# A change to a kernel

A Trainium2 kernel in raw Bass. Each change is traced through the code before it is run; then its result is given, and at the end why.

## The inputs

From the reference program:

~~~python
kernel_name = 'mk_conv_seq_d2_conv_nchw128_r2_345388'
~~~

The reference program's inputs, by name, type and shape:

~~~text
x: float32 [8, 64, 64, 64]
L0_conv_gn_g: float32 [64]
L0_conv_gn_b: float32 [64]
L0_conv_ciw: float32 [64, 64]
L0_conv_cib: float32 [64]
L0_conv_pe: float32 [1000, 64]
L0_conv_ln1g: float32 [64]
L0_conv_ln1b: float32 [64]
L0_conv_wq: float32 [64, 64]
L0_conv_bq: float32 [64]
L0_conv_wk: float32 [64, 64]
L0_conv_bk: float32 [64]
L0_conv_wv: float32 [64, 64]
L0_conv_bv: float32 [64]
L0_conv_win: float32 [192, 64]
L0_conv_bin_: float32 [192]
L0_conv_wout: float32 [64, 64]
L0_conv_bout: float32 [64]
L0_conv_ln2g: float32 [64]
L0_conv_ln2b: float32 [64]
L0_conv_w1: float32 [128, 64]
L0_conv_b1: float32 [128]
L0_conv_w2: float32 [128, 64]
L0_conv_b2: float32 [128]
L0_conv_w3: float32 [64, 128]
L0_conv_b3: float32 [64]
L0_conv_cow: float32 [64, 64]
L0_conv_cob: float32 [64]
L1_conv_w1: float32 [64, 64, 3, 3]
L1_conv_b1: float32 [64]
L1_conv_w2: float32 [64, 64, 3, 3]
L1_conv_b2: float32 [64]
~~~

## The kernel

This version passes the check below. Parts that the changes do not touch are left out, as marked.

~~~python
import concourse.bass as bass
from concourse import mybir
from contextlib import ExitStack
B, C, HW = 8, 64, 64
HEADS = 8
HD = C // HEADS
HID = 2 * C
PIX = HW * HW
TILE = 2 * HW
TILES = PIX // TILE
PAIRS = B // 2
P = 2 * C
SLOTS = HW // 2 + 1
PADW = HW + 2
STEPS = 3
H_STEP = 1.0 / 3.0
TAPS = 3
PRODS = 4
DUO = HW // 2
POOL_I = 3
F32, F32R = mybir.dt.float32, mybir.dt.float32r
ALU, ACT, AX = mybir.AluOpType, mybir.ActivationFunctionType, mybir.AxisListType
K_ID, K_CEN, K_MEAN, K_GRP, K_END = 0, P, 2 * P, 3 * P, 4 * P
def wait(eng, sem, n):
    if isinstance(n, int) and n <= 0:
        return
    eng.wait_ge(sem, n)
def setup_weights(nc, d, top):
    with ExitStack() as ctx:
        def sb(name, shape, dt=F32):
            return ctx.enter_context(nc.sbuf_tensor(name, shape, dt))
        def ps(name, shape):
            return ctx.enter_context(nc.psum_tensor(name, shape, F32))
        def sem(name):
            return ctx.enter_context(nc.semaphore(name))
# ... lines 36 to 81 left out
        GN_G, GN_B, LN1G, LN1B, BQ, BK, BV, CIB, B3, LN2B = range(10)
        ident, center = top["consts"][:, K_ID:K_ID + P], top["consts"][:, K_CEN:K_CEN + P]
        group = sb("group", [P, P])
        def twice(name):
            rows, width = d[name].shape
            return d[name].unsqueeze(1).broadcast_to([rows, 2, width])
        def column(name):
            return d[name].rearrange("(n a) -> n a", a=1)
# ... lines 90 to 113 left out
        def x_pair(p):
            return d["x"][2 * p:2 * p + 2].rearrange("b c h w -> (b c) (h w)")
        blocks = [(ky, a, b, slot) for ky in range(TAPS) for a in range(2) for b in range(2) for slot in range(2)
                  if 2 * slot + a - b == ky]
        BLOCKS = len(blocks)
# ... lines 119 to 138 left out
        def conv_weights_pool(pool, k):
# ... lines 140 to 143 left out
            pool.wait_ge(convf_out, BLOCKS * (k + 1))
            pool.tensor_tensor(outer[:, :, :], convf[:, :, 0, :], convf[:, :, 2, :], ALU.add).then_inc(outer_done, 1)
            pool.wait_ge(outer_done, k + 1)
            for j, op in ((2, ALU.add), (3, ALU.subtract)):
                pool.tensor_tensor(convu[:, :, j, :], outer[:, :, :], convf[:, :, 1, :], op).then_inc(sides_done, 1)
            pool.wait_ge(whi_done, k + 1)
            pool.tensor_tensor(top["cwl"][k][:, :, :, :], convu[:, :, :, :], top["cwh"][k][:, :, :, :].bitcast(F32),
                               ALU.subtract).then_inc(wlo_done, 1)
        @block.vector
        def _(dve):
            n = [0]
            def link(ins, name=None):
                n[0] += 1
                ins.then_inc(dve_done, 1)
                dve.wait_ge(dve_done, n[0])
                if name:
                    at[name] = n[0]
# ... lines 161 to 173 left out
            def low_weights(i):
                dve.wait_ge(wcat_act, i + 1)
                link(dve.scalar_tensor_tensor(top["wcat_lo"][0:C, i, :], wall[:, :], ga[:, i:i + 1],
                                              top["wcat_hi"][0:C, i, :].bitcast(F32), ALU.mult, ALU.subtract))
# ... lines 178 to 248 left out
            link(dve.tensor_copy(beta[:, 0, :], pt[1][0:B, 0:4 * C]))
            link(dve.tensor_tensor(beta[:, 1, :], pt[1][0:B, 0:4 * C], beta[:, 0, :].bitcast(F32), ALU.subtract), "beta")
            for i in range(4, B):
                low_weights(i)
        @block.sync
        def _(sp):
            for dst, src in core[0::2]:
                sp.dma_start(dst, src).then_inc(core_loaded, 16)
            for p in range(PAIRS):
                sp.dma_start(xst[:, PIX * p:PIX * (p + 1)], x_pair(p)).then_inc(xin[p], 16)
            sp.dma_start(top["xt"][:, :, :], d["x"].rearrange("b c h w -> c b (h w)")[:, :, 0:TILE])\
                .then_inc(top["xt_in"], 16)
            sp.wait_ge(dve_done, at["beta"])
            for part, weights in enumerate((top["wcat_hi"], top["wcat_lo"])):
                sp.dma_start(weights[C:C + 1, :, :].bitcast(F32), beta[:, part, :].bitcast(F32)).then_inc(beta_moved, 16)
            sp.wait_ge(beta_moved, 32)
        @block.scalar
        def _(act):
            for dst, src in core[1::2]:
                act.dma_start(dst, src).then_inc(core_loaded, 16)
            act.wait_ge(taps_loaded, 16 * len(taps))
            for k in range(2):
                conv_weights_act(act, k)
            act.wait_ge(dve_done, at["ga"])
            for i in range(B):
                act.activation(top["wcat_hi"][0:C, i, :], wall[:, :], ACT.Identity, scale=ga[:, i:i + 1])\
                    .then_inc(wcat_act, 1)
        @block.gpsimd
        def _(pool):
            for dst, src in taps:
                pool.dma_start(dst, src).then_inc(taps_loaded, 16)
            for dst, src in rest:
                pool.dma_start(dst, src).then_inc(rest_loaded, 16)
            for k in range(2):
                conv_weights_pool(pool, k)
            pool.wait_ge(dve_done, at["gvar"])
            pool.tensor_tensor(ga[:, :], gvar[:, :], gexp[:, :], ALU.pow).then_inc(rs_ready, 1)
        @block.tensor
        def _(pe):
            def need(name):
                pe.wait_ge(dve_done, at[name])
            pe.wait_ge(core_loaded, all_core)
            for t in range(3):
                m = pe.transpose(pt[0][0:C, C * t:C * (t + 1)], win[:, t, :], ident[0:C, 0:C])
            m.then_inc(pe_done, 1)
            pe.transpose(pt[1][:, 0:C], wout2[:, :, :].rearrange("p a b -> p (a b)"), ident[0:C, 0:C])
            pe.transpose(pt[1][0:C, 2 * C:2 * C + B], pen[:, :], ident[0:B, 0:B])
            pe.transpose(pt[1][:, C:2 * C], cow2[:, :, :].rearrange("p a b -> p (a b)"),
                         ident[0:C, 0:C]).then_inc(pe_done, 1)
            pe.transpose(pt[2][:, 0:HID], w1n[:, :, :].rearrange("p a b -> p (a b)"), ident)
            pe.transpose(pt[2][:, HID:2 * HID], w2n[:, :, :].rearrange("p a b -> p (a b)"),
                         ident).then_inc(pe_done, 1)
            need("wiT")
            for t in range(3):
# ... lines 303 to 320 left out
            for k in range(2):
                pe.wait_ge(cw2_done, 2 * (k + 1))
                wait(pe, convf_out, BLOCKS * k)
                for ky in range(TAPS):
                    for kx in range(TAPS):
                        m = pe.transpose(pt[3 + ky][:, C * kx:C * (kx + 1)],
                                         cw2[:, TAPS * ky + kx, :, :].rearrange("p a b -> p (a b)"), ident[0:C, 0:C])
                m.then_inc(taps_mm, 1)
            need("means")
# ... lines 330 to 338 left out
            need("cvec")
            pe.matmul(pt[1][0:B, 0:4 * C], cvec[:, :], basis[:, :], start=True, stop=True).then_inc(pe_done, 1)
def attention_block(nc, d, top):
    with ExitStack() as ctx:
        def sb(name, shape, dt=F32):
            return ctx.enter_context(nc.sbuf_tensor(name, shape, dt))
        def ps(name, shape):
            return ctx.enter_context(nc.psum_tensor(name, shape, F32))
        def sem(name):
            return ctx.enter_context(nc.semaphore(name))
        N = PAIRS * TILE
        S = B * B * HEADS
        raw = [sb(f"raw{k}", [P, B, 3 * C]) for k in range(2)]
        qkv = [sb(f"qkv{k}", [P, B, 3 * C]) for k in range(2)]
        xr = [sb(f"xr{k}", [P, B, HW]) for k in range(2)]
        prod1 = sb("prod1", [P, HD, S])
        prod2 = sb("prod2", [P, B, B * C])
        st1 = sb("st1", [P, B, 6])
        tiny = sb("tiny", [P, 4, B])
        rstd1 = sb("rstd1", [P, B])
        rstd2 = sb("rstd2", [P, B])
        var2 = sb("var2", [P, B])
        scoresT = sb("scoresT", [P, 4, P])
        smax = sb("smax", [P, C])
        shifted = sb("shifted", [P, S])
        exps = shifted
        den = smax
        rden = sb("rden", [P, C])
        attn = sb("attn", [P, S])
        z = sb("z", [P, N])
        z1 = [sb(f"z1_{k}", [P, N]) for k in range(2)]
# ... lines 370 to 373 left out
        q_ps = [ps(f"q_ps{k}", [P, 2, 4 * C]) for k in range(2)]
        b2 = ps("b2", [P, 512])
        b3 = ps("b3", [P, 512])
        b4 = ps("b4", [P, 512])
        b5 = ps("b5", [P, 512])
# ... lines 379 to 381 left out
        xhi_done, xlo_done, rows_zeroed = sem("xhi_done"), sem("xlo_done"), sem("rows_zeroed")
        xr_in = [sem("xr_in0"), sem("xr_in1")]
        qkv_mm, scoresT_mm, scores_mm, av_mm = sem("qkv_mm"), sem("scoresT_mm"), sem("scores_mm"), sem("av_mm")
        z1_mm, cen2_mm, g_mm, var2_mm = sem("z1_mm"), sem("cen2_mm"), sem("g_mm"), sem("var2_mm")
        rstd2_mm, a_mm, out_mm = sem("rstd2_mm"), sem("a_mm"), sem("out_mm")
        raw_out, scoresT_out, z_out, z1_out = sem("raw_out"), sem("scoresT_out"), sem("z_out"), sem("z1_out")
        sq2_out, cen2_out, exp_out, gelu_out = sem("sq2_out"), sem("cen2_out"), sem("exp_out"), sem("gelu_out")
        stats_done, tiny_done, smax_done, shift_done = sem("stats_done"), sem("tiny_done"), sem("smax_done"), sem("shift_done")
        den_done, rden_done, qkv_done, p1_dve = sem("den_done"), sem("rden_done"), sem("qkv_done"), sem("p1_dve")
        p2_dve, tn2_done, gated_done, x_done = sem("p2_dve"), sem("tn2_done"), sem("gated_done"), sem("x_done")
        var2_done = sem("var2_done")
        rstd1_done, rstd2_done, attn_done = sem("rstd1_done"), sem("rstd2_done"), sem("attn_done")
        p1_pool, p2_pool = sem("p1_pool"), sem("p2_pool")
        ident, center = top["consts"][:, K_ID:K_ID + P], top["consts"][:, K_CEN:K_CEN + P]
        cmean = top["consts"][:, K_MEAN:K_MEAN + P]
        cols = top["cols"]
        ND, NP = B - POOL_I, POOL_I
        x_flat = d["x"].rearrange("b c h w -> c b (h w)")
        x_rows = d["x"].rearrange("b c h w -> c b h w")
        xs = top["xs"]
        def upto(n):
            return min(n, TILES) if isinstance(n, int) else n
        def p1_product(eng, k, i, es=slice(0, HD)):
            v = qkv[k]
            n = es.stop - es.start
            q = v[:, i, 0:C].rearrange("p (e h) -> p e h", h=HEADS)[:, es].unsqueeze(2).broadcast_to([P, n, B, HEADS])
            kk = v[:, :, C:2 * C].rearrange("p j (e h) -> p e j h", h=HEADS)[:, es]
            out = prod1[:, es, C * i:C * (i + 1)].rearrange("p e (j h) -> p e j h", h=HEADS)
            return eng.tensor_tensor(out, q, kk, ALU.mult)
        def p2_product(eng, k, j):
            a = attn[:, :].rearrange("p (i j h) -> p j i h", i=B, j=B)[:, j].unsqueeze(3).broadcast_to([P, B, HEADS, HD])
            v = qkv[k][:, j, 2 * C:3 * C].rearrange("p (h e) -> p h e", h=HEADS).unsqueeze(1).broadcast_to([P, B, HEADS, HD])
            out = prod2[:, j, :].rearrange("p (i h e) -> p i h e", i=B, h=HEADS)
            return eng.tensor_tensor(out, a, v, ALU.mult)
        def pe_qkv(pe, t, k, g):
            if g % 2 == 0:
                pe.wait_ge(xlo_done, 2 * t + g // 2 + 1)
            wait(pe, raw_out, 4 * t + g - 1)
            for e in range(2):
                for n, (x, w) in enumerate((("xt_hi", "wcat_hi"), ("xt_hi", "wcat_lo"), ("xt_lo", "wcat_hi"))):
                    m = pe.matmul(q_ps[g % 2][:, e, :], top[x][:, 2 * g + e, :], top[w][:, 2 * g + e, :],
                                  start=(n == 0), stop=(n == 2))
            m.then_inc(qkv_mm, 1)
        def pe_scores_t(pe, t):
            wait(pe, p1_dve, (ND + 1) * (t + 1))
            wait(pe, p1_pool, NP * (t + 1))
            wait(pe, tn2_done, t - 2)
            for blk in range(4):
                for e in range(HD):
                    m = pe.matmul(b2[:, P * blk:P * (blk + 1)], prod1[:, e, P * blk:P * (blk + 1)], ident,
                                  start=(e == 0), stop=(e == HD - 1), is_transpose=True)
            m.then_inc(scoresT_mm, 1)
        def pe_scores(pe, t):
            wait(pe, scoresT_out, t + 1)
            wait(pe, shift_done, t)
            wait(pe, gelu_out, 2 * (t - 1))
            for blk in range(4):
                m = pe.transpose(b3[:, P * blk:P * (blk + 1)], scoresT[:, blk, :], ident)
            m.then_inc(scores_mm, 1)
        def pe_av(pe, t):
            wait(pe, p2_dve, ND * (t + 1))
            wait(pe, p2_pool, NP * (t + 1))
            wait(pe, gated_done, 2 * t - 1)
            for p in range(PAIRS):
                for j in range(B):
                    if p == PAIRS - 1 and j == B - 1:
                        wait(pe, x_done, 4 * (t - 1))
                    m = pe.matmul(b4[:, TILE * p:TILE * (p + 1)], prod2[:, j, P * p:P * (p + 1)], ident,
                                  start=(j == 0), stop=(j == B - 1), is_transpose=True)
            m.then_inc(av_mm, 1)
        def pe_z1(pe, t):
            wait(pe, z_out, t + 1)
            wait(pe, gated_done, 2 * t)
            wait(pe, tkeep_out, t + 1)
            pe.matmul(b6[:, :], top["woutT"][:, :], z[:, :], start=True, stop=False)
            for p in range(PAIRS):
                m = pe.matmul(b6[:, TILE * p:TILE * (p + 1)], tkeep[:, 2 * p:2 * p + 2, :], ident,
                              start=False, stop=(p == PAIRS - 1), is_transpose=True)
            m.then_inc(z1_mm, 1)
# ... lines 461 to 463 left out
        def pe_center(pe, t, k):
            wait(pe, z1_out, t + 1)
            pe.matmul(b4[:, :], center, z1[k][:, :], start=True, stop=True).then_inc(cen2_mm, 1)
        def pe_g(pe, t, k, e):
            if e == 1:
                wait(pe, shift_done, upto(t + 2))
            half = slice(C * e, C * e + C)
            pe.matmul((b6, b3)[e][:, :], top["w2T"][half, :], z1[k][half, :], start=True, stop=True).then_inc(g_mm, 1)
        def pe_var2(pe, t):
            wait(pe, sq2_out, t + 1)
            wait(pe, cen2_out, t + 1)
            for p in range(PAIRS):
                m = pe.matmul(b4[:, P * p:P * (p + 1)], sq2[:, TILE * p:TILE * (p + 1)], cmean, start=True, stop=True)
            m.then_inc(var2_mm, 1)
        def pe_rstd2(pe, t):
            wait(pe, rrep_done, t + 1)
            wait(pe, scoresT_out, upto(t + 3))
            for p in range(PAIRS):
                m = pe.transpose(b2[:, TILE * p:TILE * (p + 1)],
                                 rrep[:, 2 * p:2 * p + 2, :].rearrange("p a b -> p (a b)"), ident)
            m.then_inc(rstd2_mm, 1)
        rrep = sb("rrep", [P, B, C])
        rrep_done = sem("rrep_done")
        def pe_a(pe, t, e):
            if e == 0:
                wait(pe, tn2_done, t + 1)
                wait(pe, var2_done, t + 1)
            else:
                wait(pe, gelu_out, 2 * t + 1)
            half = slice(C * e, C * e + C)
            pe.matmul((b4, b6)[e][:, :], top["w1T"][half, :], tn2[half, :], start=True, stop=True).then_inc(a_mm, 1)
        def rows(ap, r):
            return ap.rearrange("p (q r w) -> p r q w", q=PAIRS, r=2)[:, r]
        def out_of(e, r):
            return (b5, b7)[e][C * (1 - r):C * (1 - r) + C, 0:PAIRS * HW]
        def pe_cow(pe, t, k, e):
            if isinstance(t, int):
                wait(pe, x_done, 4 * t)
            half = slice(C * e, C * e + C)
            for r in range(2):
                pe.matmul(out_of(e, r), top["cowT"][half, :], rows(z1[k][half, :], r), start=True, stop=False)
        def pe_out(pe, t, e):
            wait(pe, gated_done, 2 * t + e + 1)
            for r in range(2):
                m = pe.matmul(out_of(e, r), top["w3T"][:, :], rows(gated[e][:, :], r), start=False, stop=True)
            m.then_inc(out_mm, 1)
        def act_xhi(act, t):
            act.wait_ge(xt_in, 16 * (t + 1))
            wait(act, qkv_mm, 4 * t)
            act.activation(top["xt_hi"][0:C, :, :], top["xt"][:, :, :], ACT.Identity).then_inc(xhi_done, 1)
        def pool_xlo(pool, t):
            pool.wait_ge(xhi_done, t + 1)
            wait(pool, xlo_done, 2 * t)
            for half in range(2):
                imgs = slice(half * B // 2, (half + 1) * B // 2)
                pool.tensor_tensor(top["xt_lo"][0:C, imgs, :], top["xt"][:, imgs, :],
                                   top["xt_hi"][0:C, imgs, :].bitcast(F32), ALU.subtract).then_inc(xlo_done, 1)
        def act_raw(act, t, k, g):
            wait(act, qkv_mm, 4 * t + g + 1)
            if g == 0:
                wait(act, tkeep_out, t - 1)
                wait(act, stats_done, B * (t - 1))
                wait(act, qkv_done, B * (t - 1))
            act.activation(traw[k][:, 2 * g:2 * g + 2, :], q_ps[g % 2][:, :, 0:C], ACT.Identity)
            act.activation(raw[k][:, 2 * g:2 * g + 2, :], q_ps[g % 2][:, :, C:4 * C], ACT.Identity)\
                .then_inc(raw_out, 1)
        def act_scores_t(act, t):
            wait(act, scoresT_mm, t + 1)
            wait(act, scores_mm, t)
            act.activation(scoresT[:, :, :].rearrange("p a b -> p (a b)"), b2[:, :], ACT.Identity).then_inc(scoresT_out, 1)
        def act_keep(act, t, k):
            wait(act, raw_out, 4 * (t + 1))
            wait(act, z1_mm, t)
            act.activation(tkeep[:, :, :], traw[k][:, :, :], ACT.Identity).then_inc(tkeep_out, 1)
        def act_z(act, t):
            wait(act, av_mm, t + 1)
            wait(act, z1_mm, t)
            act.activation(z[:, :], b4[:, :], ACT.Identity).then_inc(z_out, 1)
        def act_z1(act, t, k):
            wait(act, z1_mm, t + 1)
            act.activation(z1[k][:, :], b6[:, :], ACT.Identity, bias=cols[:, 1:2]).then_inc(z1_out, 1)
        def act_center(act, t):
            wait(act, cen2_mm, t + 1)
            wait(act, var2_mm, t)
            wait(act, tn2_done, t)
            act.activation(sq2[:, :], b4[:, :], ACT.Square).then_inc(sq2_out, 1)
            act.activation(cen2[:, :], b4[:, :], ACT.Identity).then_inc(cen2_out, 1)
        def act_exp(act, t):
            wait(act, shift_done, t + 1)
            wait(act, attn_done, t)
            wait(act, den_done, t)
            act.activation(exps[:, :], shifted[:, :], ACT.Exp, scale=float(HD) ** -0.5).then_inc(exp_out, 1)
        def act_gelu(act, t, e):
            wait(act, g_mm, 2 * t + e + 1)
            wait(act, gated_done, 2 * t + e - 1)
            act.activation(gel[e][:, :], (b6, b3)[e][:, :], ACT.Gelu, bias=cols[:, 3:4]).then_inc(gelu_out, 1)
        def dve_softmax_max(dve, t):
            wait(dve, scores_mm, t + 1)
            wait(dve, rden_done, t)
            view = b3[:, :].rearrange("p (i j h) -> p i h j", i=B, j=B)
            dve.tensor_reduce(smax[:, :].rearrange("p (i h) -> p i h", i=B), view, AX.X, ALU.max).then_inc(smax_done, 1)
            wait(dve, smax_done, t + 1)
            wait(dve, attn_done, t)
            top_of = smax[:, :].rearrange("p (i h) -> p i h", i=B).unsqueeze(2).broadcast_to([P, B, B, HEADS])
            dve.tensor_tensor(shifted[:, :].rearrange("p (i j h) -> p i j h", i=B, j=B),
                              b3[:, :].rearrange("p (i j h) -> p i j h", i=B, j=B), top_of, ALU.subtract)\
                .then_inc(shift_done, 1)
        def dve_softmax_sum(dve, t):
            wait(dve, exp_out, t + 1)
            wait(dve, rden_done, t)
            dve.tensor_reduce(den[:, :].rearrange("p (i h) -> p i h", i=B),
                              exps[:, :].rearrange("p (i j h) -> p i h j", i=B, j=B), AX.X, ALU.add).then_inc(den_done, 1)
            wait(dve, den_done, t + 1)
            wait(dve, attn_done, t)
            dve.reciprocal(rden[:, :], den[:, :]).then_inc(rden_done, 1)
        def dve_stats(dve, t, k, g):
            wait(dve, raw_out, 4 * t + g + 1)
            if g == 0:
                wait(dve, tiny_done, 5 * t)
            for i in (2 * g, 2 * g + 1):
                dve.bn_stats(st1[:, i, :], traw[k][:, i, :]).then_inc(stats_done, 1)
        def dve_var1(dve, t, step):
            if step == 0:
                wait(dve, stats_done, B * (t + 1))
                wait(dve, rstd1_done, t)
                dve.tensor_tensor(tiny[:, 0, :], st1[:, :, 1], st1[:, :, 4], ALU.subtract).then_inc(tiny_done, 1)
                dve.tensor_tensor(tiny[:, 1, :], st1[:, :, 2], st1[:, :, 5], ALU.add).then_inc(tiny_done, 1)
            if step == 1:
                wait(dve, tiny_done, 5 * t + 2)
                dve.scalar_tensor_tensor(tiny[:, 2, :], tiny[:, 0, :], 0.25, tiny[:, 0, :], ALU.mult, ALU.mult)\
                    .then_inc(tiny_done, 1)
                dve.tensor_scalar(tiny[:, 1, :], tiny[:, 1, :], 1.0 / C, 1e-5, ALU.mult, ALU.add).then_inc(tiny_done, 1)
            if step == 2:
                wait(dve, tiny_done, 5 * t + 4)
                dve.tensor_tensor(tiny[:, 3, :], tiny[:, 2, :], tiny[:, 1, :], ALU.add).then_inc(tiny_done, 1)
        def dve_qkv(dve, t, k):
            wait(dve, rstd1_done, t + 1)
            wait(dve, p2_pool, NP * (t - 1))
            wait(dve, p2_dve, ND * (t - 1))
            for i in range(B):
                dve.scalar_tensor_tensor(qkv[k][:, i, :], raw[k][:, i, :], rstd1[:, i:i + 1], top["brep"][:, :],
                                         ALU.mult, ALU.add).then_inc(qkv_done, 1)
        def dve_p1(dve, t, k, images):
            wait(dve, qkv_done, B * (t + 1))
            wait(dve, scoresT_mm, t)
            for i in images:
                p1_product(dve, k, i).then_inc(p1_dve, 1)
            p1_product(dve, k, ND, slice(0, HD // 2)).then_inc(p1_dve, 1)
        def dve_rrep(dve, t):
            wait(dve, rstd2_done, t + 1)
            wait(dve, rstd2_mm, t)
            dve.tensor_scalar(rrep[:, :, :], rstd2[:, :].unsqueeze(2).broadcast_to([P, B, C]), 1.0, None, ALU.mult)\
                .then_inc(rrep_done, 1)
        def dve_p2(dve, t, k, js):
            wait(dve, attn_done, t + 1)
            wait(dve, av_mm, t)
            for j in js:
                p2_product(dve, k, j).then_inc(p2_dve, 1)
        def dve_var2(dve, t):
            wait(dve, var2_mm, t + 1)
            wait(dve, rstd2_done, t)
            dve.tensor_scalar(var2[:, :], b4[:, ::C], 1e-5, None, ALU.add).then_inc(var2_done, 1)
        def dve_tn2(dve, t):
            wait(dve, rstd2_mm, t + 1)
            wait(dve, cen2_out, t + 1)
            wait(dve, a_mm, 2 * t)
            dve.tensor_tensor(tn2[:, :], b2[:, :], cen2[:, :], ALU.mult).then_inc(tn2_done, 1)
        def dve_gated(dve, t, e):
            wait(dve, a_mm, 2 * t + e + 1)
            wait(dve, gelu_out, 2 * t + e + 1)
            wait(dve, out_mm, 2 * t + e - 1)
            dve.scalar_tensor_tensor(gated[e][:, :], (b4, b6)[e][:, :], cols[:, 2:3], gel[e][:, :], ALU.add, ALU.mult)\
                .then_inc(gated_done, 1)
        def dve_x(dve, t, k, e, rs=(0, 1)):
            if isinstance(t, int):
                dve.wait_ge(xr_in[k], 32 * ((t - k) // 2 + 1))
            else:
                dve.wait_ge(xr_in[k], (t - k) * 16 + 32)
            wait(dve, out_mm, 2 * t + e + 1)
            for r in rs:
                half = slice(C * (1 - r), C * (1 - r) + C)
                dve.scalar_tensor_tensor(
                    xs[half, e::2, bass.ds(t + r, 1), :].rearrange("p q s w -> p q (s w)"),
                    out_of(e, r).rearrange("p (q w) -> p q w", q=PAIRS), cols[half, 4:5], xr[k][half, e::2, :],
                    ALU.add, ALU.add).then_inc(x_done, 1)
        def pool_rstd1(pool, t):
            wait(pool, tiny_done, 5 * t + 5)
            wait(pool, qkv_done, B * t)
            pool.tensor_tensor(rstd1[:, :], tiny[:, 3, :], top["half"][:, :], ALU.pow).then_inc(rstd1_done, 1)
        def pool_attn(pool, t):
            wait(pool, rden_done, t + 1)
            wait(pool, p2_dve, ND * t)
            wait(pool, p2_pool, NP * t)
            r = rden[:, :].rearrange("p (i h) -> p i h", i=B).unsqueeze(2).broadcast_to([P, B, B, HEADS])
            pool.tensor_tensor(attn[:, :].rearrange("p (i j h) -> p i j h", i=B, j=B),
                               exps[:, :].rearrange("p (i j h) -> p i j h", i=B, j=B), r, ALU.mult).then_inc(attn_done, 1)
        def pool_p2(pool, t, k, js):
            wait(pool, attn_done, t + 1)
            wait(pool, av_mm, t)
            for j in js:
                p2_product(pool, k, j).then_inc(p2_pool, 1)
        def pool_rstd2(pool, t):
            wait(pool, var2_done, t + 1)
            wait(pool, rrep_done, t)
            pool.tensor_tensor(rstd2[:, :], var2[:, :], top["half"][:, :], ALU.pow).then_inc(rstd2_done, 1)
        def pool_p1(pool, t, k):
            wait(pool, qkv_done, B * (t + 1))
            wait(pool, scoresT_mm, t)
            for i in range(ND, B):
                p1_product(pool, k, i, slice(HD // 2 if i == ND else 0, HD)).then_inc(p1_pool, 1)
        def sp_xt(sp, t):
            wait(sp, xlo_done, 2 * t)
            src = x_flat[:, :, bass.ds(t * TILE, TILE)]
            sp.dma_start(top["xt"][:, :, :], src).then_inc(xt_in, 16)
        def sp_xr(sp, t, k):
            wait(sp, x_done, 4 * (t - 1))
            for r in range(2):
                half = slice(C * (1 - r), C * (1 - r) + C)
                sp.dma_start(xr[k][half, :, :],
                             x_rows[:, :, bass.ds(2 * t + r, 1), :].rearrange("c b r w -> c b (r w)")).then_inc(xr_in[k], 16)
        def pe_iteration(pe, t, k, new, mid, cur, old, last):
            if mid:
                pe_scores_t(pe, t + 1)
            if new:
                pe_qkv(pe, t + 2, k, 0)
            if old:
                pe_rstd2(pe, t - 1)
            if mid:
                pe_scores(pe, t + 1)
            if new:
                pe_qkv(pe, t + 2, k, 1)
                pe_qkv(pe, t + 2, k, 2)
            if old:
                pe_a(pe, t - 1, 0)
                pe_a(pe, t - 1, 1)
            if new:
                pe_qkv(pe, t + 2, k, 3)
            if cur:
                pe_av(pe, t)
            if old:
                pe_cow(pe, t - 1, 1 - k, 0)
                pe_cow(pe, t - 1, 1 - k, 1)
            if cur:
                pe_z1(pe, t)
            if old:
                pe_out(pe, t - 1, 0)
                pe_out(pe, t - 1, 1)
            if cur:
                pe_center(pe, t, k)
                pe_g(pe, t, k, 0)
                pe_g(pe, t, k, 1)
                pe_var2(pe, t)
        def act_iteration(act, t, k, new, mid, cur, old, last):
            if cur:
                act_keep(act, t, k)
            if mid:
                act_scores_t(act, t + 1)
            if new:
                act_raw(act, t + 2, k, 0)
                act_raw(act, t + 2, k, 1)
            if mid:
                act_exp(act, t + 1)
            if new:
                act_raw(act, t + 2, k, 2)
                act_raw(act, t + 2, k, 3)
            if not isinstance(t, int) or t + 3 < TILES:
                act_xhi(act, t + 3)
            if cur:
                act_z(act, t)
                act_z1(act, t, k)
                act_center(act, t)
                act_gelu(act, t, 0)
                act_gelu(act, t, 1)
        def dve_iteration(dve, t, k, new, mid, cur, old, last):
            if cur:
                dve_p2(dve, t, k, range(0, 2))
            if old:
                dve_rrep(dve, t - 1)
            if cur:
                dve_p2(dve, t, k, range(2, ND))
            if old:
                dve_tn2(dve, t - 1)
            if mid:
                dve_softmax_max(dve, t + 1)
            if new:
                dve_stats(dve, t + 2, k, 0)
                dve_stats(dve, t + 2, k, 1)
            if old:
                dve_gated(dve, t - 1, 0)
                dve_gated(dve, t - 1, 1)
            if last:
                dve_x(dve, t - 2, k, 0, (0,))
            if new:
                dve_stats(dve, t + 2, k, 2)
                dve_stats(dve, t + 2, k, 3)
            for step in range(3):
                if new:
                    dve_var1(dve, t + 2, step)
                if last:
                    dve_x(dve, t - 2, k, *((0, (1,)), (1, (0,)), (1, (1,)))[step])
            if mid:
                dve_softmax_sum(dve, t + 1)
            if new:
                dve_qkv(dve, t + 2, k)
                dve_p1(dve, t + 2, k, range(ND))
            if cur:
                dve_var2(dve, t)
        def pool_iteration(pool, t, k, new, mid, cur, old, last):
            if old:
                pool_rstd2(pool, t - 1)
            if new:
                pool_xlo(pool, t + 2)
            if cur:
                pool_p2(pool, t, k, range(ND, B))
            if new:
                pool_rstd1(pool, t + 2)
            if mid:
                pool_attn(pool, t + 1)
            if new:
                pool_p1(pool, t + 2, k)
        def sp_iteration(sp, t, k, new, mid, cur, old, last):
            if not isinstance(t, int) or t + 4 < TILES:
                sp_xt(sp, t + 4)
            if cur:
                sp_xr(sp, t, k)
        def run(eng, iteration):
            def peeled(t):
                exists = [0 <= u < TILES for u in (t + 2, t + 1, t, t - 1, t - 2)]
                iteration(eng, t, t % 2, *exists)
            first, last = 4, TILES - 4
            for t in range(-2, first):
                peeled(t)
            with eng.Fori(first // 2, last // 2) as pair:
                for k in range(2):
                    iteration(eng, pair * 2 + k, k, True, True, True, True, True)
            for t in range(last, TILES + 2):
                peeled(t)
        block = ctx.enter_context(nc.Block())
        @block.tensor
        def _(pe):
            run(pe, pe_iteration)
        @block.scalar
        def _(act):
            act_xhi(act, 0)
            run(act, act_iteration)
        @block.vector
        def _(dve):
            dve.memset(xs[0:C, :, 0, :], 0.0).then_inc(rows_zeroed, 1)
            dve.memset(xs[C:P, :, SLOTS - 1, :], 0.0).then_inc(rows_zeroed, 1)
            run(dve, dve_iteration)
        @block.gpsimd
        def _(pool):
            run(pool, pool_iteration)
        @block.sync
        def _(sp):
            sp_xt(sp, 1)
            run(sp, sp_iteration)
def conv_steps(nc, d, top):
    with ExitStack() as ctx:
        def sb(name, shape, dt=F32):
            return ctx.enter_context(nc.sbuf_tensor(name, shape, dt))
        def sem(name):
            return ctx.enter_context(nc.semaphore(name))
        QA = [(0, 7), (7, 7), (14, 7), (21, 6), (27, 6)]
        QM = [(8 * q, 8) for q in range(4)]
        NA, NM = len(QA), len(QM)
        PER_STEP = NA + NM
        PER_IMAGE = STEPS * PER_STEP
        MOST = 8
        RING = 3
# ... lines 834 to 840 left out
        mixed = [sb(f"mixed{k}", [P, MOST, PRODS, DUO]) for k in range(RING)]
        cur = sb("cur", [P, SLOTS, PADW])
        banks = [[ctx.enter_context(nc.psum_tensor(f"conv{k}_{h}", [P, 2, MOST, DUO], F32)) for h in range(2)]
                 for k in range(4)]
# ... lines 845 to 849 left out
        ZEROED = 1 + 4 + RING
        def slot_tile(slots, last):
            return [q for q, (s0, cnt) in enumerate(slots) if s0 <= last < s0 + cnt][0]
        def bank_free(n):
            before = [k for k in range(n) if k % 4 == n % 4]
            return before[-1] + 1 if before else [k for k in range(PER_IMAGE) if k % 4 == n % 4][-1] + 1 - PER_IMAGE
        def pairs(view):
            return view.rearrange("p s (j two) -> p two s j", two=2)
        def stored_tile(img, s0, cnt):
            return xs[:, bass.ds(img, 1), s0:s0 + cnt, :].rearrange("p b s w -> p (b s) w")
        def fetch(act, q, x):
            s0, cnt = QA[q]
            act.activation(cur[:, s0:s0 + cnt, 1:1 + HW], x, ACT.Identity).then_inc(fetched, 1)
        def target(n):
            s, c, q = tiles[n]
            s0, cnt = (QM, QA)[c][q]
            hi, lo = ((m_hi, m_lo), (a_hi, a_lo))[c]
            s0 += 1 - c
            return hi[:, s0:s0 + cnt, :, :], lo[:, s0:s0 + cnt, :, :], cnt
        def mixes(last, n):
            return not (last and n >= PER_IMAGE - NA)
        def mix03(eng, src, cnt, v, r):
            if not (isinstance(v, int) and v < RING):
                eng.wait_ge(lo03_done, v - RING + 1)
            eng.tensor_tensor(mixed[r][:, 0:cnt, 0:2, :].rearrange("p s two j -> p two s j"),
                              pairs(src[:, :, 0:HW]), pairs(src[:, :, 2:2 + HW]), ALU.subtract).then_inc(mix03_done, 1)
        def mix12(eng, src, cnt, v, r):
            if not (isinstance(v, int) and v < RING):
                eng.wait_ge(lo12_done, v - RING + 1)
            even = src[:, :, 1:1 + HW].rearrange("p s (j two) -> p s j two", two=2)[:, :, :, 0]
            odd = src[:, :, 1:1 + HW].rearrange("p s (j two) -> p s j two", two=2)[:, :, :, 1]
            eng.tensor_tensor(mixed[r][:, 0:cnt, 2, :], even, odd, ALU.add).then_inc(mix12_done, 1)
            eng.tensor_tensor(mixed[r][:, 0:cnt, 3, :], odd, even, ALU.subtract).then_inc(mix12_done, 1)
        def act_hi03(act, exists, n, v, r):
            if exists:
                hi, lo, cnt = target(n)
                act.wait_ge(mix03_done, v + 1)
                act.activation(hi[:, :, 0:2, :], mixed[r][:, 0:cnt, 0:2, :], ACT.Identity).then_inc(hi03_done, 1)
        def act_hi12(act, exists, n, v, r):
            if exists:
                hi, lo, cnt = target(n)
                act.wait_ge(mix12_done, 2 * v + 2)
                act.activation(hi[:, :, 2:4, :], mixed[r][:, 0:cnt, 2:4, :], ACT.Identity).then_inc(hi12_done, 1)
        def dve_lo(dve, n, v, r):
            hi, lo, cnt = target(n)
            dve.wait_ge(hi03_done, v + 1)
            dve.tensor_tensor(lo[:, :, 0:2, :], mixed[r][:, 0:cnt, 0:2, :], hi[:, :, 0:2, :].bitcast(F32),
                              ALU.subtract).then_inc(lo03_done, 1)
        def pool_lo(pool, n, v, r):
            hi, lo, cnt = target(n)
            pool.wait_ge(hi12_done, v + 1)
            pool.tensor_tensor(lo[:, :, 2:4, :], mixed[r][:, 0:cnt, 2:4, :], hi[:, :, 2:4, :].bitcast(F32),
                               ALU.subtract).then_inc(lo12_done, 1)
        def pe_image(pe, img, first):
            base = img * PER_IMAGE
# ... lines 905 to 925 left out
        def act_m1(act, img, n, first):
            s, c, q = tiles[n]
            cnt = (QM, QA)[c][q][1]
            act.wait_ge(conv_mm, img * PER_IMAGE + n + 1)
            if not (first and n < RING):
                act.wait_ge(sums_done, 2 * (img * PER_IMAGE + n - RING + 1))
            act.activation(m1b[n % RING][:, 0:cnt, :], banks[n % 4][1][:, 0, 0:cnt, :], ACT.Identity,
                           bias=cols[:, (6, 8)[c]:(7, 9)[c]]).then_inc(m1_out, 1)
        def act_result(act, img, n, last):
            s, c, q = tiles[n]
            s0, cnt = QA[q]
            act.wait_ge(x_added, img * (XA * STEPS) + XA * s + adds(q + 1))
            act.activation(stored_tile(img, s0, cnt), cur[:, s0:s0 + cnt, 1:1 + HW], ACT.Relu).then_inc(result_done, 1)
            if not last:
                act.wait_ge(staged, img * NA + q + 1)
                act.wait_ge(result_done, img * NA + q + 1)
                fetch(act, q, hidden[n % RING][:, 0:cnt, 1:1 + HW])
# ... lines 943 to 961 left out
        XA = NA + 2
        def adds(q):
            return q + (q >= 1) + (q == NA)
        def dve_image(dve, img, first, last):
            base = img * PER_IMAGE
            for n, (s, c, q) in enumerate(tiles):
# ... lines 968 to 978 left out
                if c == 1:
# ... lines 980 to 987 left out
                    for part, p0, pc in parts:
                        xv = pairs(cur[part, p0:p0 + pc, 1:1 + HW])
                        dve.tensor_tensor(xv, xv, y[part, :, p0 - s0:p0 - s0 + pc, :], ALU.add).then_inc(x_added, 1)
                if mixes(last, n):
                    mix03(dve, source(dve, img, n), cnt, base + n + NA, (n + NA) % RING)
        def source(eng, img, n):
            s, c, q = tiles[n]
            s0, cnt = (QM, QA)[c][q]
            if c == 0:
                eng.wait_ge(relu_done, img * (NM * STEPS) + NM * s + q + 1)
                return hidden[n % RING][:, 0:cnt, :]
            if s < STEPS - 1:
                eng.wait_ge(x_added, img * (XA * STEPS) + XA * s + adds(q + 1))
            else:
                eng.wait_ge(staged, img * NA + q + 1)
                return hidden[n % RING][:, 0:cnt, :]
            return cur[:, s0:s0 + cnt, :]
        def pool_image(pool, img, first, last):
            base = img * PER_IMAGE
            for n, (s, c, q) in enumerate(tiles):
                if mixes(last, n - 2):
                    pool_lo(pool, n - 2, base + n - 2 + NA, (n - 2 + NA) % RING)
                if mixes(last, n):
                    cnt = (QM, QA)[c][q][1]
                    mix12(pool, source(pool, img, n), cnt, base + n + NA, (n + NA) % RING)
        def first_mix(eng, mix, split, lag):
            for q, (s0, cnt) in enumerate(QA):
                eng.wait_ge(fetched, q + 1)
                mix(eng, cur[:, s0:s0 + cnt, :], cnt, q, q % RING)
                if q < NA - lag:
                    split(eng, PER_IMAGE - NA + q, q, q % RING)
        out = d["out"].rearrange("b c (p r) w -> b r c p w", r=2)
        STORED = 16 * 2 * NM
        def sp_image(sp, img):
            for q in range(NM):
                s0 = 8 * q
                sp.wait_ge(result_done, img * NA + slot_tile(QA, s0 + 8) + 1)
                sp.dma_start(out[bass.ds(img, 1), 0, :, s0:s0 + 8, :].rearrange("b c p w -> (b c) p w"),
                             xs[C:P, bass.ds(img, 1), s0:s0 + 8, :].rearrange("c b p w -> c (b p) w")).then_inc(stored, 16)
                sp.dma_start(out[bass.ds(img, 1), 1, :, s0:s0 + 8, :].rearrange("b c p w -> (b c) p w"),
                             xs[0:C, bass.ds(img, 1), s0 + 1:s0 + 9, :].rearrange("c b p w -> c (b p) w")).then_inc(stored, 16)
        block = ctx.enter_context(nc.Block())
        @block.tensor
        def _(pe):
            pe.wait_ge(zeroed, ZEROED)
            pe_image(pe, 0, True)
            with pe.Fori(1, B) as img:
                pe_image(pe, img, False)
# ... lines 1036 to 1051 left out
        def _(dve):
            dve.memset(cur[:, :, 0:PADW:PADW - 1], 0.0).then_inc(zeroed, 1)
            for t in (m_hi, m_lo):
                dve.memset(t[:, 0, :, :].bitcast(F32), 0.0).then_inc(zeroed, 1)
# ... lines 1056 to 1065 left out
        def _(pool):
            pool.wait_ge(zeroed, ZEROED)
            first_mix(pool, mix12, pool_lo, 2)
            pool_image(pool, 0, True, False)
            with pool.Fori(1, B - 1) as img:
                pool_image(pool, img, False, False)
            pool_image(pool, B - 1, False, True)
        @block.sync
        def _(sp):
            with sp.Fori(0, B) as img:
                sp_image(sp, img)
            sp.wait_ge(stored, STORED * B)
def program(nc, d):
    with ExitStack() as ctx:
        def sb(name, shape, dt=F32):
            return ctx.enter_context(nc.sbuf_tensor(name, shape, dt))
# ... lines 1082 to 1087 left out
        top["xt_in"] = ctx.enter_context(nc.semaphore("xt_in"))
        with ExitStack() as inner:
            def sbi(name, shape, dt=F32):
                return inner.enter_context(nc.sbuf_tensor(name, shape, dt))
# ... lines 1092 to 1104 left out
_INS = ["x"] + ["L0_conv_" + n for n in (
    "gn_g gn_b ciw cib pe ln1g ln1b wq bq wk bk wv bv win bin_ wout bout ln2g ln2b w1 b1 w2 b2 w3 b3 cow cob").split()] \
    + ["L1_conv_" + n for n in "w1 b1 w2 b2".split()]
def kernel(**inputs):
# ... lines 1109 to 1122 left out
    for name in _INS:
        a = np.ascontiguousarray(inputs[name])
        arrays[f"in_{name}"] = a
        d[name] = nc.dram_tensor(f"in_{name}", a.shape, mb.dt.from_np(a.dtype), kind="ExternalInput").ap()
    arrays["in_consts"] = consts
    d["consts"] = nc.dram_tensor("in_consts", consts.shape, mb.dt.float32, kind="ExternalInput").ap()
    d["out"] = nc.dram_tensor("out_y", (B, C, HW, HW), mb.dt.float32, kind="ExternalOutput").ap()
# ... lines 1130 to 1133 left out
~~~

## The check

Each version is built for the chip and then run in the instruction-level simulator with its race detector on. The run must end, and the outputs must be finite and agree with the reference within bounds. A version can fail by a data race, a semaphore race, a deadlock, NaN or inf, wrong values, a read of memory that it has not written, or a refusal by the build. The simulator fills memory that was never written with NaN and refuses most reads of bytes that still belong to an earlier tile.

## Change 1, to the kernel above

~~~diff
--- before.py
+++ after.py
@@ -17,7 +17,6 @@
 TAPS = 3
 PRODS = 4
 DUO = HW // 2
-POOL_I = 3
 F32, F32R = mybir.dt.float32, mybir.dt.float32r
 ALU, ACT, AX = mybir.AluOpType, mybir.ActivationFunctionType, mybir.AxisListType
 K_ID, K_CEN, K_MEAN, K_GRP, K_END = 0, P, 2 * P, 3 * P, 4 * P
@@ -348,10 +347,11 @@
             return ctx.enter_context(nc.semaphore(name))
         N = PAIRS * TILE
         S = B * B * HEADS
+        DUOS = B // 2
         raw = [sb(f"raw{k}", [P, B, 3 * C]) for k in range(2)]
         qkv = [sb(f"qkv{k}", [P, B, 3 * C]) for k in range(2)]
         xr = [sb(f"xr{k}", [P, B, HW]) for k in range(2)]
-        prod1 = sb("prod1", [P, HD, S])
+        prod1 = sb("prod1", [P, B * B, C])
         prod2 = sb("prod2", [P, B, B * C])
         st1 = sb("st1", [P, B, 6])
         tiny = sb("tiny", [P, 4, B])
@@ -391,27 +391,27 @@
         p2_dve, tn2_done, gated_done, x_done = sem("p2_dve"), sem("tn2_done"), sem("gated_done"), sem("x_done")
         var2_done = sem("var2_done")
         rstd1_done, rstd2_done, attn_done = sem("rstd1_done"), sem("rstd2_done"), sem("attn_done")
-        p1_pool, p2_pool = sem("p1_pool"), sem("p2_pool")
         ident, center = top["consts"][:, K_ID:K_ID + P], top["consts"][:, K_CEN:K_CEN + P]
         cmean = top["consts"][:, K_MEAN:K_MEAN + P]
         cols = top["cols"]
-        ND, NP = B - POOL_I, POOL_I
         x_flat = d["x"].rearrange("b c h w -> c b (h w)")
         x_rows = d["x"].rearrange("b c h w -> c b h w")
         xs = top["xs"]
         def upto(n):
             return min(n, TILES) if isinstance(n, int) else n
-        def p1_product(eng, k, i, es=slice(0, HD)):
+        def p1_product(eng, k, b):
             v = qkv[k]
-            n = es.stop - es.start
-            q = v[:, i, 0:C].rearrange("p (e h) -> p e h", h=HEADS)[:, es].unsqueeze(2).broadcast_to([P, n, B, HEADS])
-            kk = v[:, :, C:2 * C].rearrange("p j (e h) -> p e j h", h=HEADS)[:, es]
-            out = prod1[:, es, C * i:C * (i + 1)].rearrange("p e (j h) -> p e j h", h=HEADS)
+            q = v[:, 2 * b:2 * b + 2, 0:C].unsqueeze(2).broadcast_to([P, 2, B, C])
+            kk = v[:, :, C:2 * C].unsqueeze(1).broadcast_to([P, 2, B, C])
+            out = prod1[:, 2 * B * b:2 * B * (b + 1), :].rearrange("p (i j) c -> p i j c", i=2)
             return eng.tensor_tensor(out, q, kk, ALU.mult)
-        def p2_product(eng, k, j):
-            a = attn[:, :].rearrange("p (i j h) -> p j i h", i=B, j=B)[:, j].unsqueeze(3).broadcast_to([P, B, HEADS, HD])
-            v = qkv[k][:, j, 2 * C:3 * C].rearrange("p (h e) -> p h e", h=HEADS).unsqueeze(1).broadcast_to([P, B, HEADS, HD])
-            out = prod2[:, j, :].rearrange("p (i h e) -> p i h e", i=B, h=HEADS)
+        def p2_product(eng, k, b):
+            js = slice(2 * b, 2 * b + 2)
+            a = attn[:, :].rearrange("p (i h j) -> p j i h", i=B, h=HEADS)[:, js].unsqueeze(4)\
+                .broadcast_to([P, 2, B, HEADS, HD])
+            v = qkv[k][:, js, 2 * C:3 * C].rearrange("p j (h e) -> p j h e", h=HEADS).unsqueeze(2)\
+                .broadcast_to([P, 2, B, HEADS, HD])
+            out = prod2[:, js, :].rearrange("p j (i h e) -> p j i h e", i=B, h=HEADS)
             return eng.tensor_tensor(out, a, v, ALU.mult)
         def pe_qkv(pe, t, k, g):
             if g % 2 == 0:
@@ -423,12 +423,12 @@
                                   start=(n == 0), stop=(n == 2))
             m.then_inc(qkv_mm, 1)
         def pe_scores_t(pe, t):
-            wait(pe, p1_dve, (ND + 1) * (t + 1))
-            wait(pe, p1_pool, NP * (t + 1))
             wait(pe, tn2_done, t - 2)
-            for blk in range(4):
+            for blk in range(DUOS):
+                wait(pe, p1_dve, DUOS * t + blk + 1)
                 for e in range(HD):
-                    m = pe.matmul(b2[:, P * blk:P * (blk + 1)], prod1[:, e, P * blk:P * (blk + 1)], ident,
+                    m = pe.matmul(b2[:, P * blk:P * (blk + 1)],
+                                  prod1[:, 2 * B * blk:2 * B * (blk + 1), HEADS * e:HEADS * (e + 1)], ident,
                                   start=(e == 0), stop=(e == HD - 1), is_transpose=True)
             m.then_inc(scoresT_mm, 1)
         def pe_scores(pe, t):
@@ -439,8 +439,7 @@
                 m = pe.transpose(b3[:, P * blk:P * (blk + 1)], scoresT[:, blk, :], ident)
             m.then_inc(scores_mm, 1)
         def pe_av(pe, t):
-            wait(pe, p2_dve, ND * (t + 1))
-            wait(pe, p2_pool, NP * (t + 1))
+            wait(pe, p2_dve, DUOS * (t + 1))
             wait(pe, gated_done, 2 * t - 1)
             for p in range(PAIRS):
                 for j in range(B):
@@ -564,18 +563,23 @@
             dve.tensor_reduce(smax[:, :].rearrange("p (i h) -> p i h", i=B), view, AX.X, ALU.max).then_inc(smax_done, 1)
             wait(dve, smax_done, t + 1)
             wait(dve, attn_done, t)
-            top_of = smax[:, :].rearrange("p (i h) -> p i h", i=B).unsqueeze(2).broadcast_to([P, B, B, HEADS])
-            dve.tensor_tensor(shifted[:, :].rearrange("p (i j h) -> p i j h", i=B, j=B),
-                              b3[:, :].rearrange("p (i j h) -> p i j h", i=B, j=B), top_of, ALU.subtract)\
+            top_of = smax[:, :].rearrange("p (i h) -> p i h", i=B).unsqueeze(3).broadcast_to([P, B, HEADS, B])
+            dve.tensor_tensor(shifted[:, :].rearrange("p (i h j) -> p i h j", i=B, j=B), view, top_of, ALU.subtract)\
                 .then_inc(shift_done, 1)
         def dve_softmax_sum(dve, t):
             wait(dve, exp_out, t + 1)
             wait(dve, rden_done, t)
             dve.tensor_reduce(den[:, :].rearrange("p (i h) -> p i h", i=B),
-                              exps[:, :].rearrange("p (i j h) -> p i h j", i=B, j=B), AX.X, ALU.add).then_inc(den_done, 1)
+                              exps[:, :].rearrange("p (i h j) -> p i h j", i=B, j=B), AX.X, ALU.add).then_inc(den_done, 1)
             wait(dve, den_done, t + 1)
             wait(dve, attn_done, t)
             dve.reciprocal(rden[:, :], den[:, :]).then_inc(rden_done, 1)
+        def dve_attn(dve, t):
+            wait(dve, rden_done, t + 1)
+            wait(dve, p2_dve, DUOS * t)
+            r = rden[:, :].unsqueeze(2).broadcast_to([P, C, B])
+            dve.tensor_tensor(attn[:, :].rearrange("p (g j) -> p g j", j=B),
+                              exps[:, :].rearrange("p (g j) -> p g j", j=B), r, ALU.mult).then_inc(attn_done, 1)
         def dve_stats(dve, t, k, g):
             wait(dve, raw_out, 4 * t + g + 1)
             if g == 0:
@@ -598,27 +602,25 @@
                 dve.tensor_tensor(tiny[:, 3, :], tiny[:, 2, :], tiny[:, 1, :], ALU.add).then_inc(tiny_done, 1)
         def dve_qkv(dve, t, k):
             wait(dve, rstd1_done, t + 1)
-            wait(dve, p2_pool, NP * (t - 1))
-            wait(dve, p2_dve, ND * (t - 1))
+            wait(dve, p2_dve, DUOS * (t - 1))
             for i in range(B):
                 dve.scalar_tensor_tensor(qkv[k][:, i, :], raw[k][:, i, :], rstd1[:, i:i + 1], top["brep"][:, :],
                                          ALU.mult, ALU.add).then_inc(qkv_done, 1)
-        def dve_p1(dve, t, k, images):
+        def dve_p1(dve, t, k):
             wait(dve, qkv_done, B * (t + 1))
             wait(dve, scoresT_mm, t)
-            for i in images:
-                p1_product(dve, k, i).then_inc(p1_dve, 1)
-            p1_product(dve, k, ND, slice(0, HD // 2)).then_inc(p1_dve, 1)
+            for b in range(DUOS):
+                p1_product(dve, k, b).then_inc(p1_dve, 1)
         def dve_rrep(dve, t):
             wait(dve, rstd2_done, t + 1)
             wait(dve, rstd2_mm, t)
             dve.tensor_scalar(rrep[:, :, :], rstd2[:, :].unsqueeze(2).broadcast_to([P, B, C]), 1.0, None, ALU.mult)\
                 .then_inc(rrep_done, 1)
-        def dve_p2(dve, t, k, js):
+        def dve_p2(dve, t, k, bs):
             wait(dve, attn_done, t + 1)
             wait(dve, av_mm, t)
-            for j in js:
-                p2_product(dve, k, j).then_inc(p2_dve, 1)
+            for b in bs:
+                p2_product(dve, k, b).then_inc(p2_dve, 1)
         def dve_var2(dve, t):
             wait(dve, var2_mm, t + 1)
             wait(dve, rstd2_done, t)
@@ -650,27 +652,10 @@
             wait(pool, tiny_done, 5 * t + 5)
             wait(pool, qkv_done, B * t)
             pool.tensor_tensor(rstd1[:, :], tiny[:, 3, :], top["half"][:, :], ALU.pow).then_inc(rstd1_done, 1)
-        def pool_attn(pool, t):
-            wait(pool, rden_done, t + 1)
-            wait(pool, p2_dve, ND * t)
-            wait(pool, p2_pool, NP * t)
-            r = rden[:, :].rearrange("p (i h) -> p i h", i=B).unsqueeze(2).broadcast_to([P, B, B, HEADS])
-            pool.tensor_tensor(attn[:, :].rearrange("p (i j h) -> p i j h", i=B, j=B),
-                               exps[:, :].rearrange("p (i j h) -> p i j h", i=B, j=B), r, ALU.mult).then_inc(attn_done, 1)
-        def pool_p2(pool, t, k, js):
-            wait(pool, attn_done, t + 1)
-            wait(pool, av_mm, t)
-            for j in js:
-                p2_product(pool, k, j).then_inc(p2_pool, 1)
         def pool_rstd2(pool, t):
             wait(pool, var2_done, t + 1)
             wait(pool, rrep_done, t)
             pool.tensor_tensor(rstd2[:, :], var2[:, :], top["half"][:, :], ALU.pow).then_inc(rstd2_done, 1)
-        def pool_p1(pool, t, k):
-            wait(pool, qkv_done, B * (t + 1))
-            wait(pool, scoresT_mm, t)
-            for i in range(ND, B):
-                p1_product(pool, k, i, slice(HD // 2 if i == ND else 0, HD)).then_inc(p1_pool, 1)
         def sp_xt(sp, t):
             wait(sp, xlo_done, 2 * t)
             src = x_flat[:, :, bass.ds(t * TILE, TILE)]
@@ -736,11 +721,11 @@
                 act_gelu(act, t, 1)
         def dve_iteration(dve, t, k, new, mid, cur, old, last):
             if cur:
-                dve_p2(dve, t, k, range(0, 2))
+                dve_p2(dve, t, k, range(0, 1))
             if old:
                 dve_rrep(dve, t - 1)
             if cur:
-                dve_p2(dve, t, k, range(2, ND))
+                dve_p2(dve, t, k, range(1, DUOS))
             if old:
                 dve_tn2(dve, t - 1)
             if mid:
@@ -765,7 +750,10 @@
                 dve_softmax_sum(dve, t + 1)
             if new:
                 dve_qkv(dve, t + 2, k)
-                dve_p1(dve, t + 2, k, range(ND))
+            if mid:
+                dve_attn(dve, t + 1)
+            if new:
+                dve_p1(dve, t + 2, k)
             if cur:
                 dve_var2(dve, t)
         def pool_iteration(pool, t, k, new, mid, cur, old, last):
@@ -773,14 +761,8 @@
                 pool_rstd2(pool, t - 1)
             if new:
                 pool_xlo(pool, t + 2)
-            if cur:
-                pool_p2(pool, t, k, range(ND, B))
             if new:
                 pool_rstd1(pool, t + 2)
-            if mid:
-                pool_attn(pool, t + 1)
-            if new:
-                pool_p1(pool, t + 2, k)
         def sp_iteration(sp, t, k, new, mid, cur, old, last):
             if not isinstance(t, int) or t + 4 < TILES:
                 sp_xt(sp, t + 4)
~~~

### Trace

1. Hunks in order.
- `POOL_I`, `ND`, `NP`, `p1_pool`, `p2_pool` go; `DUOS = 4` arrives.
- `prod1` goes from [P, 8, 512] to [P, 64, 64].
- `p1_product` and `p2_product` take a pair of images per instruction.
- `pe_scores_t` waits per block on `p1_dve` and reads a strided slice of `prod1`.
- `pe_av` waits for the products on `p2_dve` alone.
- `shifted`/`exps`/`attn` change from (i j h) to (i h j).
- `dve_attn` replaces `pool_attn`; `pool_p1` and `pool_p2` go.
- `dve_qkv`, `dve_p1`, `dve_p2` get new counts; `dve_iteration` and `pool_iteration` are reordered.

2. Space. Old `prod1` is 8*512 = 4096 fp32 per partition, new is 64*64 = 4096. No other buffer grows.

3. First-product values. Channel c of q and k is e*8+h, as the old `(e h)` split shows. New `q` is [P,2,8,64] with steps 192, 0, 1; `kk` has 0, 192, 1. `out` covers rows 16b..16b+15, row i*8+j, column c. The PE reads `prod1[:, 16*blk:16*blk+16, 8*e:8*e+8]`: 16 rows (i,j) by 8 heads, so 128 columns ordered (i j h). The old block `P*blk` of (i j h) had two values of i, all j, all h: the same order. The sum over e = 0..7 is unchanged, so b2, `scoresT` and b3 keep their layout.

4. Is that PE operand legal? It is a [P,16,8] stationary operand with steps 64 and 1. Its partitions come from dim 0, and later dims step along the partition, the form the Trainium skill gives for operands in its SBUF page. The passing code gives `tkeep[:, 2 * p:2 * p + 2, :]` as a three-dim stationary operand, though contiguous. Steps are small and the count is 128. Output is 128 fp32 columns of one bank with `start` only at e = 0, as before.

5. Softmax layout. `view` is (i, h, j) of b3. `smax` is (i h); `unsqueeze(3)` broadcasts it over j. `shifted` is written as (i h j) from `view`, shape [P,8,8,8] on all three. Only `b3` is in PSUM. The sum reads `(i h j)` as i h j and reduces j. In `dve_attn`, `rden` index g = i*8+h meets `(g j)`. Each value has the right divisor.

6. Second product. `a` reads `(i h j) -> p j i h`, slices two j and broadcasts e. `v` keeps (h e), broadcast over i. `out` is `p j i h e` over `prod2[:, js, :]`, element i*64+h*8+e, as before. Shapes are all [P,2,8,8,8]. `pe_av` still reads `prod2[:, j, P*p:...]`.

7. Are four free dims accepted? The Trainium skill's DVE scalar-operand page names the two-tensor layout as three 3-D patterns. For `a` the steps are j 1, i 64, h 8, e 0; i and h fold into 64 at step 8, giving 3 dims. For `v`: j 192, i 0, (h e) 64 at step 1, again 3. `out` is contiguous. Each operand therefore fits three dims once adjacent dims are folded; with the old (i j h) layout, i step 64 and h step 1 would not fold. Element counts are 1024 each. Whether the builder folds is not visible in the printed lines; the encoding has a legal form, which leaves a residual risk and no refusal shown. The other new operands have at most three free dims.

8. First product against PE, counts. `dve_p1` makes 4 increments per t. Block blk waits `DUOS * t + blk + 1`: t=0 gives 1..4; t=1 gives 5..8; t=15 gives 61..64; t=31 gives 125..128. All increments come from one DVE queue, which is strict FIFO by the skill. When PE reads block 0, DVE may write block 1, elements 1024..2047, disjoint from 0..1023. Overwriting is held by `wait(dve, scoresT_mm, t)`, whose increment sits on the last matmul; matmuls complete in order.

9. Did the old full wait protect b2? `scores_t(1)` in t=0 has `tn2_done` at -1, so no wait there. The reader is `act_scores_t(0)`; PE has already passed `wait(pe, scoresT_out, 1)` in `pe_scores(0)`. In a middle trip `scores_t(t+1)` waits `tn2_done` t-1, covering tn2(t-2), the last DVE reader of b2. Closed by those waits, not by p1.

10. qkv reuse. `dve_qkv(t+2)` rewrites `qkv[k]`, last read by p1(t) and p2(t). `wait(dve, p2_dve, DUOS * (t - 1))` with argument t+2 is 4(t+1), all of p2(t). p2(t) followed `attn_done`, which followed scoresT_mm(t) and hence p1(t). At argument 0 and 1 the count is at most 0, with nothing earlier. RAW into p1 is `qkv_done` at 8(t+1).

11. `attn` and its sources. `dve_attn(t+1)` waits `rden_done` t+2 and `p2_dve` 4(t+1), so p2(t) no longer reads `attn`. `exps` was awaited through `exp_out` in the sum. Overwriters: `act_exp` waits `attn_done`, `dve_softmax_max` waits `attn_done` before `shifted`, and the reciprocal waits `attn_done` before `rden`. `den` and `smax` alias each other; each rewrite waits `rden_done`, and `smax`'s use in `shifted` precedes exp_out. p2 waits `attn_done` t+1, so the same-engine RAW has a semaphore.

12. `prod2`: `wait(dve, av_mm, t)` covers the overwrite; `pe_av` waits 4(t+1), the complete set, 128 at t=31.

13. Removed Pool waits. What stays on Pool is rstd2, xlo, rstd1. `rstd1` rewrite waits `qkv_done` 8t; `rstd2` waits `rrep_done`; xt_lo overwrite is held by `xhi_done`, whose producer waits `qkv_mm` 4t. None leaned on the removed blocks.

14. Deadlock, t=-2: DVE runs stats, var1, qkv(0), p1(0); Pool supplies rstd1(0). t=-1: PE scores_t(0) has p1 = 4; DVE max(0), sum(0), qkv(1), attn(0), p1(1), which waits scoresT_mm 1, already possible. t=0: p2(0) has attn_done 1. Middle: DVE rrep(t-1) needs rstd2(t-1), which Pool issues first in its trip after rstd1(t+1), fed by DVE's trip t-1. PE rstd2(t-1) needs rrep and scoresT_out t+2, both reachable; then scores(t+1) frees max(t+1). ACT exp(t+1) needs attn_done t+1, from trip t-1. DVE's last `dve_var2(t)` needs PE's tail, which waits on shift_done t+2 and gated, all earlier in DVE's trip. PE's `x_done` 4(t-1) comes from x(t-2), also earlier.

15. Drain: t=31 has cur, old, last; no mid, so no attn(32). p2(31) has attn(31) from t=30, where mid holds. t=32 and 33 touch none of the changed helpers.

16. Names. No printed line still uses `POOL_I`, `ND`, `NP`, `p1_pool` or `p2_pool`. Lines 370-373, 379-381 and 461-463 and some bodies are left out; nothing is concluded from them.

17. Weighing: no fault was found in values, order or progress. The riskiest new access is the five-dim operand of `p2_product`; the `(i h j)` layout lets it fold to three free dims. For ordering, the tightest is `prod1` block by block, closed by `wait(pe, p1_dve, DUOS * t + blk + 1)`. A pass is expected, with a build refusal as the main alternative.

Verdict before the run: it passes the check (chance of passing: 80 in 100).

### Result

The version was refused by the build.

~~~text
AssertionError: matmul: the stationary operand (lhsT) lowers to [[4096, 128], [64, 16], [1, 8]], which must be a [K, M] pattern with exactly one free dimension (got 3 dims including the partition dim); slice or rearrange lhsT so its free dims merge (the compiler back end: "RHS AP can only have one free dimension")
  line 777, in run: peeled(t)
  line 774, in peeled: iteration(eng, t, t % 2, *exists)
  line 671, in pe_iteration: pe_scores_t(pe, t + 1)
  line 430, in pe_scores_t: m = pe.matmul(b2[:, P * blk:P * (blk + 1)],
~~~

## Trying a fix

The message refuses the stationary operand in `pe_scores_t`: 4096 over 128 is the partition dim, then 16 rows at step 64 and 8 heads at step 1. Advancing 8 heads covers 8 elements, not 64, so the two free dims cannot merge. `tkeep[:, 2 * p:2 * p + 2, :]` merges because it is contiguous, so step 4's comparison with it does not hold. The change's [P, B * B, C] layout of `prod1` set this off. A repair must give each `e` a single run of 128 columns ordered (i j h). The e-major [P, HD, S] layout does so and keeps PE's order. `p1_product` can still write two images at once if its three views run i, j, e, h. No other printed stationary operand changed by the diff has this slip.

~~~diff
--- before.py
+++ after.py
@@ -352,5 +352,5 @@
         qkv = [sb(f"qkv{k}", [P, B, 3 * C]) for k in range(2)]
         xr = [sb(f"xr{k}", [P, B, HW]) for k in range(2)]
-        prod1 = sb("prod1", [P, B * B, C])
+        prod1 = sb("prod1", [P, HD, S])
         prod2 = sb("prod2", [P, B, B * C])
         st1 = sb("st1", [P, B, 6])
@@ -402,7 +402,9 @@
         def p1_product(eng, k, b):
             v = qkv[k]
-            q = v[:, 2 * b:2 * b + 2, 0:C].unsqueeze(2).broadcast_to([P, 2, B, C])
-            kk = v[:, :, C:2 * C].unsqueeze(1).broadcast_to([P, 2, B, C])
-            out = prod1[:, 2 * B * b:2 * B * (b + 1), :].rearrange("p (i j) c -> p i j c", i=2)
+            q = v[:, 2 * b:2 * b + 2, 0:C].rearrange("p i (e h) -> p i e h", h=HEADS).unsqueeze(2)\
+                .broadcast_to([P, 2, B, HD, HEADS])
+            kk = v[:, :, C:2 * C].rearrange("p j (e h) -> p j e h", h=HEADS).unsqueeze(1)\
+                .broadcast_to([P, 2, B, HD, HEADS])
+            out = prod1[:, :, P * b:P * (b + 1)].rearrange("p e (i j h) -> p i j e h", i=2, j=B)
             return eng.tensor_tensor(out, q, kk, ALU.mult)
         def p2_product(eng, k, b):
@@ -429,5 +431,5 @@
                 for e in range(HD):
                     m = pe.matmul(b2[:, P * blk:P * (blk + 1)],
-                                  prod1[:, 2 * B * blk:2 * B * (blk + 1), HEADS * e:HEADS * (e + 1)], ident,
+                                  prod1[:, e, P * blk:P * (blk + 1)], ident,
                                   start=(e == 0), stop=(e == HD - 1), is_transpose=True)
             m.then_inc(scoresT_mm, 1)
~~~

PE again reads 128 contiguous columns, and `prod1` stays at 4096 elements. Block b still belongs to one increment of `p1_dve`, so the per-block waits hold. The new risk is four free dims in `p1_product`: q and kk fold e with h, and out folds i with j, leaving three each. `p2_product` needs the same folding, and the refusal came before either was built. A refusal there is the main way to fail. Chance of passing: 69 in 100.

The patched version passed the check.

The run confirms that the merged operand and the five-dim views of both products get through the build, and that values and waits hold in the simulator; it was not run on a chip. The patch cures the fault for the check, adding no wait and keeping paired images and per-block waits. It gives up the [P, B * B, C] layout and its contiguous 64-channel rows. "A repair must give each `e` a single run" is too strong: one uniform step, with `e` innermost in `prod1`, would also leave one free dimension.

## Why change 1 failed

The deciding rule comes from the message: outside the DoubleRow modes, a matmul's stationary operand must keep exactly one free dimension after lowering, whatever its partitions do. Before the change, the slice `prod1[:, e, P * blk:P * (blk + 1)]` met it, because i, j and h lay in one run for each e. The scatter over e was then in the vector and Pool outputs of `p1_product`, which may have several free dimensions.

On a chip. The build refuses this version, so no program exists and nothing reaches a chip.

The trace in hindsight. Step 4 went wrong. It asked whether the operand is legal and closed on the dim-0 partition rule. That rule says where partitions come from, not how many free dimensions a stationary operand may have. The step itself admitted that its `tkeep` precedent was contiguous, so it showed nothing about a pattern that cannot merge.

The printed code held a warning, though no statement of the rule: `wout2`, `cw2` and `rrep` are flattened with `"p a b -> p (a b)"` before `pe.transpose`, and the old `prod1` slice was one run. The rule itself had to be known from outside the printed code. Step 7 folded the vector operands with care, but no such folding was tried on the PE operand. Step 17 then named `p2_product` as the riskiest access; the patched version keeps it unchanged and passes.

To carry over. When a layout change alters the slice that a matmul takes as its stationary operand, write out its [step, count] pairs and check that the free dimensions merge into one: the outer step must equal the inner step times the inner count.
